# A change to a kernel

A Trainium2 kernel in Tile. Each change is traced through the code before it is run; then its result is given, and at the end why.

## The inputs

From the reference program:

~~~python
kernel_name = 'mk_seq_postln_d4_jaxref_r8_78e143'
~~~

The reference program's inputs, by name, type and shape:

~~~text
L0_attn_x: float32 [1, 1024, 256]
L0_attn_Wq: float32 [256, 2048]
L0_attn_Wk: float32 [256, 512]
L0_attn_Wv: float32 [256, 512]
L0_attn_Wo: float32 [2048, 256]
L0_attn_lam: float32 [16]
L0_ffn_Wr: float32 [256, 8]
L0_ffn_Wg: float32 [8, 256, 256]
L0_ffn_Wu: float32 [8, 256, 256]
L0_ffn_Wd: float32 [8, 256, 256]
L1_attn_Wq: float32 [256, 2048]
L1_attn_bq: float32 [2048]
L1_attn_Wk: float32 [256, 2048]
L1_attn_bk: float32 [2048]
L1_attn_Wv: float32 [256, 2048]
L1_attn_bv: float32 [2048]
L1_attn_Wo: float32 [2048, 256]
L1_attn_bo: float32 [256]
L1_ffn_w_gate_up: float32 [2048, 256]
L1_ffn_w_proj: float32 [256, 1024]
L2_attn_W_qkv: float32 [768, 256]
L2_attn_W_proj: float32 [256, 256]
L2_ffn_gate_W_packed: int32 [2048, 128]
L2_ffn_gate_scales: float32 [2048, 8]
L2_ffn_up_W_packed: int32 [2048, 128]
L2_ffn_up_scales: float32 [2048, 8]
L2_ffn_down_W_packed: int32 [256, 1024]
L2_ffn_down_scales: float32 [256, 64]
L3_attn_Wq: float32 [2048, 256]
L3_attn_Wk: float32 [512, 256]
L3_attn_Wv: float32 [512, 256]
L3_attn_Wo: float32 [256, 2048]
L3_attn_q_scale: float32 [128]
L3_attn_k_scale: float32 [128]
L3_ffn_router_w: float32 [64, 256]
L3_ffn_gate_up_proj: float32 [64, 128, 256]
L3_ffn_down_proj: float32 [64, 256, 64]
L3_ffn_shared_gate_w: float32 [64, 256]
L3_ffn_shared_up_w: float32 [64, 256]
L3_ffn_shared_down_w: float32 [256, 64]
L3_ffn_shared_expert_gate_w: float32 [1, 256]
~~~

## The kernel

This version passes the check below. Parts that the changes do not touch are left out, as marked.

~~~python
import math
from itertools import chain
from contextlib import ExitStack, contextmanager
import ml_dtypes
import numpy as np
import concourse.bass as bass
import concourse.tile as tile
from concourse import mybir
from concourse._compat import with_exitstack
from concourse.bass_types import dram_disjoint_views
from concourse.masks import make_causal_mask, make_identity
F32 = mybir.dt.float32
# ... lines 13 to 19 left out
P = 128
T = 1024
NT = T // P
D = 256
NC = D // P
HALF = 512
PAD = 64
NEG = -1e30
LN_EPS = 1e-5
E3 = 64
K3 = 8
REGION = T
ROW = D + 2 * K3 + E3
ALWAYS, MOST = 12, 60
class Kit:
    def __init__(self, ctx, tc):
        self.tc, self.nc = tc, tc.nc
        self.count = 0
        sizes = {
            "const": 1, "state": 1, "w": 10, "st": 16,
        }
        self.pools = {
            n: ctx.enter_context(tc.tile_pool(name=n, bufs=b)) for n, b in sizes.items()
        }
        self.later = []
        self.scattering = False
        self.pools["dram"] = ctx.enter_context(
            tc.tile_pool(name="dram", bufs=1, space=bass.MemoryType.DRAM)
        )
        self.constants()
    @contextmanager
    def scope(self, wide=2, **sizes):
        with ExitStack() as ctx:
            for n, b in sizes.items():
                self.pools[n] = ctx.enter_context(
                    self.tc.tile_pool(name=f"{n}_{self.count}", bufs=b, reuse_waits="tile")
# ... lines 56 to 66 left out
    def tile(self, pool, shape, dtype=F32, tag=None, bufs=None):
        self.count += 1
        tag = tag or pool
        return self.pools[pool].tile(
            list(shape), dtype, tag=tag, name=f"{tag}_{self.count}", bufs=bufs
        )
    def wide(self):
        return self.tile("wide", [P, 2 * HALF])
    def bank(self):
        return self.tile("bank", [P, HALF])
    def weights(self, shape, source):
        t = self.tile("w", shape)
        self.nc.sync.dma_start(out=t, in_=source)
        return t
# ... lines 81 to 114 left out
        self.xT = self.tile("state", [P, NC, PAD + T], tag="xT")
# ... lines 116 to 124 left out
    def in_order(self, transfers=False):
        e = mybir.EngineType
        engines = {e.PE, e.Activation, e.DVE, e.Pool}
        return self.tc.manual_schedule(engines=engines | {e.SP} if transfers else engines)
    def xcols(self, c, lo, n):
        return self.xT[:, c, PAD + lo : PAD + lo + n]
    def project(self, out, weight, lo, n):
        for c in range(NC):
            self.nc.tensor.matmul(
                out, lhsT=weight(c), rhs=self.xcols(c, lo, n), start=c == 0, stop=c == NC - 1
            )
    def project_rows(self, out, weight, lo, n=P):
# ... lines 137 to 141 left out
        ps = self.bank()
# ... lines 143 to 149 left out
        ps = ps.rearrange("p (c n) -> p c n", c=NC)
# ... lines 151 to 158 left out
        for half in range(2):
            self.norm_half(half)
    def norm_half(self, half):
        tiles = range(4 * half, 4 * half + 4)
# ... lines 163 to 208 left out
        probs = self.tile("p4", [P, 2 * HALF])
# ... lines 210 to 219 left out
        for lo in range(0, n, HALF):
# ... lines 221 to 232 left out
    def ffn(self, chunks, count, hidden, before=iter(()), lag=LAG):
        nc = self.nc
        acc = [self.wide() for _ in range(NC)]
        held = {}
        def add_up(i, half):
            size, gate, up, down, more = held[i] if half == 0 else held.pop(i)
# ... lines 239 to 261 left out
    def add_ffn(self, acc, half, scale=None):
        nc = self.nc
        yT = [self.tile("p4", [P, HALF]) for _ in range(NC)]
# ... lines 265 to 281 left out
class Pair:
    def __init__(self, k, blocks, on_pe=False):
        self.k, self.blocks, self.on_pe = k, blocks, on_pe
        self.width = 32 * sum(blocks)
        n = min(n for n in k.pt_bufs if n >= sum(blocks))
        self.pt = k.tile("pt", [P, 4, n * 32], tag=f"pt{n}", bufs=k.pt_bufs[n])
    def columns(self, slot):
        lo = 32 * self.blocks[0] if slot else 0
        return slice(lo, lo + 32 * self.blocks[slot])
    def turn(self, probs, slot):
        k, n = self.k, self.blocks[slot] * P
        if slot == 0:
            self.turned = k.tile("turned", [P, k.turned])[:, : 4 * self.width]
        squares = self.turned.rearrange("p (b r) -> p b r", b=4)[:, :, self.columns(slot)]
        k.nc.vector.transpose(
            squares.rearrange("p b (k q) -> p b k q", q=32),
            probs[:, :n].rearrange("p (k i b) -> p b k i", b=4, i=32),
        )
        if slot == 1:
            for a in range(4):
                k.nc.sync.dma_start(
                    out=self.pt[:, a, : self.width],
                    in_=self.turned[a * 32 : a * 32 + 32, :].rearrange("i (b r) -> i b r", b=4),
                )
# ... lines 306 to 308 left out
        for lo in range(0, blocks, 4):
# ... lines 310 to 319 left out
    def values(self, out, value, b, last):
        first = b >= self.blocks[0]
        lo = 32 * self.blocks[0] if first else 0
        rhs = self.pt[:, :, lo + b * 32 : lo + b * 32 + 32]
        if not first:
            rhs = self.pt[:, :, : 64 * self.blocks[0]].rearrange("p a (s r) -> p s a r", s=2)
            rhs = rhs[:, :, :, b * 32 : b * 32 + 32]
        out = out[:, P:] if first else out
        self.k.nc.tensor.matmul(
            out.rearrange("p (a q) -> p a q", q=32) if first
            else out.rearrange("p (s a q) -> p s a q", s=2, q=32),
            lhsT=value, rhs=rhs, start=b == 0, stop=last,
# ... lines 332 to 334 left out
class Pipe:
    lag = 5
    depth = 1
    def __init__(self, k, base, slope, more):
        self.k, self.base, self.slope, self.more = k, base, slope, more
        self.pairs = 0
        self.soon = []
        self.turning = []
        self.first, self.rest, self.queued, self.left = [], [], [], 0.0
# ... lines 344 to 366 stand in the diff
            if pair.on_pe:
                self.turning.append(pair.turn_on_pe(probs, slot))
            else:
                pair.turn(probs, slot)
        for waiting in self.soon, self.queued:
            for q in waiting:
                q[0] -= 1
            while waiting and waiting[0][0] <= 0:
                self.rest.append(waiting.pop(0)[1])
    def turn_on(self):
        measure = next(self.turning[0], None)
        if measure is None:
            self.turning.pop(0)
        return measure or 0.0
    def step(self):
        while self.rest:
            measure = next(self.rest[0], None)
            if measure is not None:
                return measure
            self.rest.pop(0)
    def reach(self, pairs):
        while self.pairs < pairs:
            self.left -= self.step()
    def fill(self, beat=None):
# ... lines 391 to 398 stand in the diff
                self.left -= measure
                since += measure
            if beat and since > BEAT:
                since = 0.0
# ... lines 403 to 412 stand in the diff
    nc = k.nc
    k.near, k.near_first = (k.tile("mask", [P, 2, P], BF16, tag=n) for n in ("near", "near_first"))
    mask = k.tile("mask", [P, P])
    for h in range(2):
        rows = slice(h * 64, h * 64 + 64)
        nc.gpsimd.memset(mask, 0.0)
        for first in range(2):
            sides = ((h * 64 - 1, 1, -1), (PAD - h * 64, -1, 1))
            for base, step, mult in ((-PAD, 1, 0),) if first else sides:
# ... lines 422 to 425 left out
            for b in range(2):
                if first == 0:
                    nc.gpsimd.tensor_copy(k.near[rows, b], mask[rows])
                if first == 0 or b == 0:
                    nc.gpsimd.tensor_copy(k.near_first[rows, b], mask[rows])
    k.same = k.tile("mask", [P, P], BF16, tag="same")
# ... lines 432 to 437 left out
def attn0(k, a):
# ... lines 439 to 464 left out
    def rotated(weight, half, first, second, scale):
        parts = []
# ... lines 467 to 486 left out
    def operands(g, half):
# ... lines 488 to 493 left out
        if heads:
            cols = slice(PAD + half * HALF, PAD + (half + 1) * HALF)
            own = [slice(j * 64, j * 64 + 64) for j in range(2)]
# ... lines 497 to 520 left out
    k.moe_rows = k.tile("dram", [T, D], tag="moe_rows")
# ... lines 522 to 538 left out
        ps = k.bank()[:, :16].rearrange("p (t e) -> p t e", t=2)
# ... lines 540 to 559 left out
        ps = k.bank()
# ... lines 561 to 572 left out
        for _ in operands(*runs[0]):
            pass
        units = [(g, t) for g in range(4) for t in range(NT)]
# ... lines 576 to 648 left out
    by = total.rearrange("p (r f b) -> p r f b", r=2, f=2)
    factor, sums, norm = (st[:, 2 + i, :4].rearrange("p (r b) -> p r b", r=2) for i in range(3))
# ... lines 651 to 667 left out
    norm = st[:, 4, :4]
# ... lines 669 to 679 left out
    for at in range(4):
# ... lines 681 to 715 left out
    gu = k.tile("gu", [P, 8, NC, 512])
    wd = k.tile("wd", [P, 8, NC, D])
    rows = k.moe_rows
    results = k.tile("dram", [blocks * P, D], tag="moe_results")
# ... lines 720 to 729 left out
        return k.tile("route", shape, dtype)
    before, all_ones = (k.tile("route", [P, P], BF16, tag=n, bufs=1) for n in ("before", "ones"))
# ... lines 732 to 736 left out
    count = k.tile("route", [P, P], I32, tag="count", bufs=1)
    nc.gpsimd.iota(count, pattern=[[1, P]], base=0, channel_multiplier=0)
    cols = k.tile("route", [P, P], tag="cols", bufs=1)
    nc.gpsimd.tensor_copy(cols, count)
    part = k.tile("route", [P, 1], I32, tag="part", bufs=1)
    nc.gpsimd.iota(part, pattern=[[1, 1]], base=0, channel_multiplier=1)
    place = k.tile("route", [P, 1], tag="place", bufs=1)
    nc.gpsimd.tensor_copy(place, part)
    mine = k.tile("route", [P, 2, NT, 8], tag="mine", bufs=1)
# ... lines 746 to 765 left out
    sums = [small([P, 16]) for _ in range(4)]
# ... lines 767 to 769 left out
    for i, by in enumerate((1, 2, 4)):
# ... lines 771 to 774 left out
    at = k.tile("route", [P, NT, 8], tag="at", bufs=1)
# ... lines 776 to 782 left out
    slot = small([P, 2 * NT])
    nc.vector.tensor_reduce(slot, mine.rearrange("p k t e -> p (k t) e"), axis=AX.X, op=ALU.add)
    slots = k.tile("const", [P, 2 * NT], I32, tag="slots")
    nc.vector.tensor_copy(slots, slot)
    column, block = small([P, 2 * NT], I32), small([P, 2 * NT], I32)
    nc.vector.tensor_scalar(column, slots, 127, None, ALU.bitwise_and)
    nc.vector.tensor_scalar(block, slots, 7, None, ALU.logical_shift_right)
    is_column = k.tile("route", [P, 2 * NT, P], BF16, tag="is_column", bufs=1)
    is_block = k.tile("route", [P, 2, NT, 2, blocks], BF16, tag="is_block", bufs=1)
    hit = k.tile("route", [P, 2, NT, blocks], tag="hit", bufs=1)
# ... lines 793 to 803 left out
    ps = k.bank()[:, : 2 * blocks].rearrange("p (i b) -> p i b", i=2)
# ... lines 805 to 814 left out
    passed = k.tile("route", [P, blocks, 7], tag="passed", bufs=1)
# ... lines 816 to 821 left out
    experts = k.tile("route", [P, blocks], I32, tag="experts", bufs=1)
# ... lines 823 to 825 left out
    tokens = k.tile("route", [P, blocks], I32, tag="tokens", bufs=1)
# ... lines 827 to 838 left out
        ps = k.bank()[:, :D]
# ... lines 840 to 843 left out
        xTs[b] = k.tile("xT", [P, NC, P])
        nc.vector.tensor_copy(xTs[b], two_transposes(taken_rows.pop(b)))
    def hidden(b):
        e = nc.tensor.value_load(experts[0:1, b : b + 1], min_val=0, max_val=7)
        ps, x = k.bank(), xTs.pop(b)
        for c in range(NC):
            nc.tensor.matmul(
                ps, lhsT=x[:, c, :], rhs=gu[:, bass.ds(e, 1), c, :],
                start=c == 0, stop=c == NC - 1,
            )
        s, h = k.tile("s", [P, D]), k.tile("h", [P, D])
        nc.scalar.activation(s, ps[:, :D], AF.Silu)
        nc.vector.scalar_tensor_tensor(h, s, 7.0, ps[:, D:], ALU.min, ALU.mult)
        hs[b] = e, h
    def turned_hidden(b):
        e, h = hs.pop(b)
        hTs[b] = e, k.tile("hT", [P, NC, P])
# ... lines 861 to 863 left out
        ps = k.bank()[:, :D]
# ... lines 865 to 889 left out
def attn1(k, a):
# ... lines 891 to 918 left out
    for _ in load(0):
# ... lines 920 to 925 left out
        ps = k.bank()[:, :256]
        k.project(ps, lambda c: wq[j // 4][:, c, (j % 4) * P : (j % 4 + 1) * P], g * 256, 256)
        out = queries[g].rearrange("p h (t j) -> p h t j", j=16)[:, :, :, j]
        ps = ps.rearrange("p (h t) -> p h t", h=4)
        nc.scalar.activation(out, ps, AF.Identity, bias=scaled_bq[:, j : j + 1], scale=scale)
# ... lines 931 to 933 left out
        ps, at = k.bank(), 4 * g + h
# ... lines 935 to 941 left out
        ps = k.bank()
# ... lines 943 to 961 left out
        while piece not in done:
# ... lines 963 to 977 left out
    units = [(g, h, half, s) for g in range(4) for h in range(4) for half in range(2) for s in range(4)]
# ... lines 979 to 991 left out
    def attend(g, h, half, pair, units):
        count = 4 * half + 2 * pair + 2
        ensure(make_values, g, count - 1)
        out = k.bank()[:, : 2 * P]
        for b in range(count):
            last = b == count - 1
# ... lines 998 to 1002 left out
        at = 4 * g + h
# ... lines 1004 to 1011 left out
    results, slots, prob = k.moe
# ... lines 1013 to 1024 left out
        at = t % 4
# ... lines 1026 to 1030 left out
    beside, now = ffn2_weights(k, a), [0, 0]
    pipe = Pipe(k, 1.85, 0.36, more)
    with k.in_order(transfers=True):
        for t in range(NT):
            two = k.tile("ot", [P, 2, D])
# ... lines 1036 to 1038 left out
        for t, count in ((0, 0), (2, 3), (4, 4), (6, 5)):
# ... lines 1040 to 1046 left out
        for count, (g, h, half, s) in enumerate(units):
# ... lines 1048 to 1071 left out
        for _ in pipe.drain():
            pass
        for _ in beside:
# ... lines 1075 to 1088 left out
    ps = k.bank()
    nc.tensor.matmul(ps, lhsT=k.blocks, rhs=size, start=True, stop=True)
# ... lines 1091 to 1099 left out
def ffn1_weights(k, a):
    k.ternary = []
    for j in range(2):
        for n in ("gate", "up", "down"):
            k.ternary.append(k.tile("dram", [P, 2, HALF], BF16, tag=f"ternary_{n}{j}"))
            for i in range(2):
                out = k.ternary[-1][:, i, :]
                if n == "down":
                    at = (4 * j + 2 * i) * P
                    rows = a["L1_ffn_w_proj"][at : at + 2 * P, :]
                    rows = rows.rearrange("(n p) h -> p n h", p=P)
                    yield ternary(k, rows, [P, 2, D], out)
                else:
# ... lines 1113 to 1134 stand in the diff
        for c in range(NC):
            for i, part in enumerate(xs):
                nc.tensor.matmul(
                    out, lhsT=weight[:, c, :], rhs=part[:, c, lo : lo + HALF],
                    start=c == i == 0, stop=c == i == 1,
                )
    def add_up(i, half):
        gate, up, down = tiles[i // 4 * 3 : i // 4 * 3 + 3]
        cols = slice(i % 4 * P, (i % 4 + 1) * P)
        down = down.rearrange("p a (b h) -> p (a b) h", b=2)[:, i % 4, :]
        g, u = k.bank(), k.bank()
        project(g, gate[:, :, cols], half * HALF)
        project(u, up[:, :, cols], half * HALF)
        s, h, square = (k.tile("t2", [P, HALF]) for _ in range(3))
        nc.scalar.activation(s, g, AF.Silu)
        nc.vector.tensor_tensor(h, s, u, ALU.mult)
        parts = [k.tile("t2", [P, HALF], F32R) for _ in range(2)]
        k.split2(h, *parts)
        total = squares[:, half * HALF : (half + 1) * HALF]
        if i == 0:
            nc.gpsimd.tensor_tensor(total, h, h, ALU.mult)
# ... lines 1156 to 1161 stand in the diff
                    acc[m][:, half * HALF : (half + 1) * HALF],
                    lhsT=down[:, m * P : (m + 1) * P], rhs=part,
                    start=i == n == 0, stop=i == 7 and n == 1,
                )
    def finish(half):
        ps = k.bank()[:, :4]
        for i in range(4):
            at = (4 * half + i) * P
            nc.tensor.matmul(
                ps[:, i : i + 1], lhsT=squares[:, at : at + P], rhs=k.ones, start=True, stop=True
            )
        norm = k.rsqrt(ps, 4, float(np.finfo(np.float32).eps), 1.0 / 1024)
        k.add_ffn(acc, half, norm)
    for i in range(8 + k.LAG):
# ... lines 1176 to 1179 left out
        if i == 7:
            finish(0)
    finish(1)
def attn2(k, a):
    nc = k.nc
    wq, wk, wv = (
        k.weights([P, NC, D], a[n].rearrange("(c p) f -> p c f", p=P))
# ... lines 1187 to 1223 left out
    found, ready = {}, set()
    projected, parts, placed, whole = {}, {}, {}, set()
    def project(*what):
        n, c, half = what
        projected[what] = k.bank()
        k.project(
            projected[what], lambda i: (wq, wk)[n][:, i, c * P : (c + 1) * P], half * HALF, HALF
        )
    def split_high(*what):
        parts[what] = [k.tile("parts", [P, HALF], F32R) for _ in range(2)]
# ... lines 1234 to 1246 left out
        ps = placed[n, ch, half] = k.wide().rearrange("p (i n) -> p i n", i=2)
# ... lines 1248 to 1275 left out
                to = k.tile("dram", [P, 4, HALF], tag=f"rows_{n}{c}")
# ... lines 1277 to 1282 left out
        for _ in range(3):
# ... lines 1284 to 1310 left out
        assert (ch, half) in ready
# ... lines 1312 to 1342 left out
        ps = k.wide()[:, :HALF]
        for s in range(4):
            nc.tensor.transpose(ps[:, s * P : (s + 1) * P], top[:, s, :], k.ident)
        high = k.tile("parts", [P, HALF], F32R, tag="high", bufs=1)
        tall = k.tile("parts", [P, HALF], F32R, tag="tall", bufs=2)
        nc.scalar.activation(high, ps, AF.Copy, scale=sides)
# ... lines 1349 to 1358 left out
        before = None
# ... lines 1360 to 1392 left out
        sums = k.tile("ot", [P, HALF])
# ... lines 1394 to 1400 left out
        for _ in range(4):
# ... lines 1402 to 1408 left out
        for _ in range(4):
            yield
        ps = k.wide()[:, :HALF]
        nc.tensor.matmul(ps, lhsT=pick, rhs=sums, start=True, stop=True)
# ... lines 1413 to 1423 left out
        for _ in range(2):
# ... lines 1425 to 1441 left out
        sums, inv = k.tile("ot", [P, HALF]), k.tile("ot", [P, HALF])
        outs.append(sums)
        nc.scalar.copy(sums, out)
        ps = k.bank()
        nc.tensor.matmul(ps, lhsT=pick, rhs=sums, start=True, stop=True)
# ... lines 1447 to 1455 left out
    with k.in_order():
        units = [(ch, half) for half in range(2) for ch in range(4)]
# ... lines 1458 to 1475 left out
        for _ in range(2):
# ... lines 1477 to 1494 left out
        beside = in_turn(second_half(), value_rows(1))
        for _ in range(3):
# ... lines 1497 to 1499 left out
        for ch, half in units:
# ... lines 1501 to 1518 left out
def ffn2_weights(k, a):
    nc = k.nc
    k.dequantized = []
    work = [(j, n) for j in range(4) for n in ("gate", "up", "down")]
# ... lines 1523 to 1550 left out
    for at, (j, n) in enumerate(work):
        after = work[at + 1] if at + 1 < len(work) else None
        k.dequantized.append(k.tile("dram", [P, 2, HALF], tag=f"decoded_{n}{j}"))
# ... lines 1554 to 1578 left out
                scales = load_scales(*after)
            yield
def ffn2(k, a):
# ... lines 1582 to 1588 stand in the diff
            down = down.rearrange("p i (n h) -> p i n h", n=2)
            for n in range(2):
                for i in range(2):
                    units = slice(n * 256 + i, (n + 1) * 256, 2)
                    yield (
                        P, lambda c, w=gate, s=units: w[:, c, s],
                        lambda c, w=up, s=units: w[:, c, s], down[:, i, n, :], None,
                    )
    def hidden(g, u, half, more):
        t, h = (k.tile("t2", [P, HALF]) for _ in range(2))
        nc.scalar.activation(t, g, AF.Square)
        nc.vector.tensor_scalar(t, t, 0.044715, 1.0, ALU.mult, ALU.add)
        nc.vector.tensor_tensor(t, g, t, ALU.mult)
        nc.scalar.activation(t, t, AF.Tanh, scale=0.7978845608028654)
        nc.vector.scalar_tensor_tensor(h, t, 1.0, g, ALU.add, ALU.mult)
        nc.vector.scalar_tensor_tensor(h, h, 0.5, u, ALU.mult, ALU.mult)
        return h
    k.ffn(chunks(), 16, hidden)
def attn3(k, a):
# ... lines 1608 to 1612 left out
    wk, wv = (
        k.weights([P, NC, 512], a[n].rearrange("(c p) f -> p c f", p=P))
# ... lines 1615 to 1627 left out
    for _ in load(0):
# ... lines 1629 to 1632 left out
    before, all_ones = (
        book[:, n : n + 64].bitcast(BF16) for n in (202, 266)
    )
    k.book, k.base, k.gate = book, base, book[:, 330:338]
# ... lines 1637 to 1643 left out
    def close(t, n, rstd=None):
        at = t % 4
# ... lines 1646 to 1648 left out
        work = k.tile("w", [P, 2 * HALF])
# ... lines 1650 to 1664 left out
        ps = k.bank()[:, : NC * n * P].rearrange("p (c n) -> p c n", c=NC)
# ... lines 1666 to 1684 left out
        low, total, inv, gate = (st[:, i, :] for i in range(4))
# ... lines 1686 to 1794 left out
    def make_factors(g, half):
        sums, ps = added.pop((g, half)), k.bank()
# ... lines 1797 to 1829 left out
    def more():
# ... lines 1831 to 1874 left out
    with k.in_order(transfers=True):
        for at, (g, b) in enumerate(turns):
# ... lines 1877 to 1887 left out
            if True:
                ensure(make_factors, g, b // 4)
                for h in range(4):
                    if h % 2 == 0:
                        pipe.reach(at * 2 + h // 2 - 4)
                        pair = Pair(k, (b + 1, b + 1), on_pe=(g, h) == (3, 2))
                    pipe.unit(
# ... lines 1895 to 1907 left out
            close_on()
        k.drained = True
        while k.closing or sending:
# ... lines 1911 to 1919 stand in the diff
            for half in range(2):
                self.k.nc.tensor.matmul(
                    ps[64 * half : 64 * half + 64, :],
                    lhsT=self.gate_up[:, c, 64 * j : 64 * j + 64],
                    rhs=self.k.xcols(c, half * HALF, HALF), start=c == 0, stop=c == NC - 1,
                )
        return ps
    def gate(self):
        self.k.nc.scalar.activation(self.h, self.project(0), AF.Silu)
    def up(self):
        self.k.nc.vector.tensor_tensor(self.h, self.h, self.project(1), ALU.mult)
    def add(self):
        k = self.k
        for t in range(4):
            ys = k.wide()
            for half in range(2):
                rows = slice(64 * half, 64 * half + 64)
                k.nc.tensor.matmul(
                    ys[:, half * HALF : half * HALF + D],
                    lhsT=self.h[rows, t * P : (t + 1) * P], rhs=self.down[rows, :],
                    start=True, stop=True,
                )
            for half in range(2):
                at = 4 * half + t
                k.nc.vector.scalar_tensor_tensor(
                    k.x[:, at, :], ys[:, half * HALF : half * HALF + D], k.gate[:, at : at + 1],
                    k.x[:, at, :], ALU.mult, ALU.add,
                )
def more_blocks(k, ids, column):
    nc = k.nc
    def small(shape, dtype=F32):
        return k.tile("route", shape, dtype)
    sums = [small([P, 32 + E3]) for _ in range(2)]
    for t in sums:
        nc.vector.memset(t[:, :32], 0.0)
    many, number, count = small([P, E3], I32), small([P, E3]), small([P, E3])
    nc.vector.tensor_scalar(many, k.base, -98.0, None, ALU.add)
    nc.vector.scalar_tensor_tensor(count, ids, -float(REGION), many, ALU.mult, ALU.add)
    nc.vector.tensor_scalar(many, count, 0.0, None, ALU.max)
    nc.vector.tensor_scalar(many, many, 5, None, ALU.logical_shift_right)
    nc.vector.tensor_copy(number, many)
    nc.vector.tensor_copy(sums[0][:, 32:], number)
    for i, by in enumerate((1, 2, 4, 8, 16, 32)):
        a, b = sums[i % 2], sums[1 - i % 2]
        nc.vector.tensor_tensor(b[:, 32:], a[:, 32:], a[:, 32 - by : 32 + E3 - by], ALU.add)
    ends = sums[0][:, 32:]
    shape = [P, 2, E3]
    passed = k.tile("route", shape, tag="passed", bufs=1)
    columns = k.tile("two", [P, 2])
# ... lines 1969 to 1974 left out
    expert, start, held, row = (k.tile("two", [P, 2]) for _ in range(4))
# ... lines 1976 to 1990 left out
    where = k.tile("route", [1, 64, 8], I32, tag="where", bufs=1)
# ... lines 1992 to 2003 left out
    keys = k.tile("route", [P, 64], tag="keys", bufs=1)
    nc.vector.tensor_copy(keys, ps)
    longest = k.tile("route", [1, 1], I32, tag="longest", bufs=1)
    nc.vector.tensor_copy(longest, ends[:1, E3 - 1 :])
    odd, sides = small([P, 64], I32), k.tile("route", [P, 64, 2], tag="sides", bufs=1)
    nc.vector.tensor_copy(odd, keys)
    nc.vector.tensor_scalar(odd, odd, 1, None, ALU.bitwise_and)
    nc.vector.tensor_copy(sides[:, :, 1], odd)
    nc.vector.tensor_scalar(sides[:, :, 0], sides[:, :, 1], 0.0, None, ALU.is_equal)
# ... lines 2013 to 2022 stand in the diff
    gu = k.tile("gu", [P, 32, 2, NC, P])
    wd = k.tile("wd", [P, 32, D])
    def weights_for(lo):
        for n in (lo, lo + 2):
            nc.sync.dma_start(
                out=gu[:, n : n + 2].rearrange("p e h c n -> p (e h c n)"),
                in_=a["L3_ffn_gate_up"][:, n * 512 : (n + 2) * 512],
            )
        nc.sync.dma_start(
# ... lines 2032 to 2038 stand in the diff
    regions = k.table.rearrange("(e r) w -> e r w", r=REGION)
    rows, few, xTs, hs, found = {}, {}, {}, {}, {}
    def load(group):
        kind, g = group
        xr = rows[group] = k.tile("xr", [P, 4, ROW])
        if kind == "own":
            step = 4 if g else 2
            for lo in range(0, 4, step):
                at = 4 * g + lo
                nc.sync.dma_start(
# ... lines 2049 to 2056 stand in the diff
            _, at = nc.values_load_multi_w_load_instructions(
                where[:, q, :4], engines=[mybir.EngineType.SP], min_val=0,
                max_val=E3 * REGION - 32,
                skip_runtime_bounds_check_because="they are clamped where they are made",
            )
            for j in range(4):
                nc.sync.dma_start(
                    out=xr[32 * j : 32 * j + 32, i, :], in_=k.table[bass.ds(at[j], 32), :]
                )
    def fetch(unit):
        (kind, g), i = unit
        if kind == "own":
            return
        q = 2 * g + i
        first, second = few[q] = [k.tile("w", [P, 4, D]) for _ in range(2)]
        ids_of = {}
        for e in (mybir.EngineType.DVE, mybir.EngineType.Activation):
            _, ids_of[e] = nc.values_load_multi_w_load_instructions(
                where[:, q, 4:], engines=[e], min_val=0, max_val=E3 - 1,
                skip_runtime_bounds_check_because="they are clamped where they are made",
            )
        for j, e in enumerate(ids_of[mybir.EngineType.DVE]):
            nc.vector.tensor_copy(
                first[:, j, :],
                gu.rearrange("p g h c n -> p (g h) (c n)")[:, bass.ds(e, 1), :].rearrange(
                    "p o n -> p (o n)"
                ),
            )
        for j, e in enumerate(ids_of[mybir.EngineType.Activation]):
            pair = (e >> 1).with_bounds(min_val=0, max_val=E3 // 2 - 1)
            nc.scalar.copy(
                second[:, j, :], wd[:, bass.ds(pair, 1), :].rearrange("p o n -> p (o n)")
            )
    def find(group):
        kind, g = group
        n = 4 if kind == "own" else 2
        xr = rows[group][:, :n, :]
        here = slice(n * g, n * g + n)
        mine = ids[:, here] if kind == "own" else keys[:, here]
        waste = (spare if kind == "own" else spare[:, E3:])[:, here]
        eq = k.tile("sel", [P, n, K3])
        at, off, index = (k.tile("sel", [P, n]) for _ in range(3))
        index = index.bitcast(I32)
        nc.vector.tensor_tensor(
            eq, xr[:, :, D : D + K3].bitcast(I32),
            mine.unsqueeze(2).to_broadcast([P, n, K3]), ALU.is_equal,
        )
        nc.vector.tensor_tensor(eq, xr[:, :, D + K3 : D + 2 * K3], eq, ALU.mult)
        nc.vector.tensor_reduce(at, eq, axis=AX.X, op=ALU.add)
        nc.vector.scalar_tensor_tensor(off, at, 0.0, waste, ALU.is_equal, ALU.mult)
        nc.vector.scalar_tensor_tensor(index, at, -1.0, off, ALU.add, ALU.add)
        combs = xr[:, :, D + 2 * K3 :]
        if kind == "own":
            scales = [combs[:, i, n * g + i : n * g + i + 1] for i in range(n)]
        else:
            shape = [P, n, E3]
            picked, scale = k.tile("picked", shape), k.tile("sel", [P, n])
            nc.vector.tensor_tensor(
                picked, ids.unsqueeze(1).to_broadcast(shape),
                mine.unsqueeze(2).to_broadcast(shape), ALU.is_equal,
            )
            nc.vector.tensor_tensor(picked, picked, combs, ALU.mult)
            nc.vector.tensor_reduce(scale, picked, axis=AX.X, op=ALU.add)
            scales = [scale[:, i : i + 1] for i in range(n)]
        found[group] = index, scales
    def turn(unit):
        (kind, g), i = unit
        n = 2 if kind == "own" else 1
        xr = rows[kind, g][:, n * i : n * i + n, :]
        ps = k.bank()[:, : NC * n * P].rearrange("p (c h n) -> p c h n", c=NC, h=n)
        for c in range(NC):
            for h in range(n):
                nc.tensor.transpose(ps[:, c, h, :], xr[:, h, c * P : (c + 1) * P], k.ident)
        xTs[unit] = k.tile("xT", [P, NC, 2, P])
        nc.vector.tensor_copy(xTs[unit][:, :, :n, :], ps)
    def hidden(unit):
        (kind, g), i = unit
        xT, ps = xTs.pop(unit), k.bank()
        if kind == "own":
            for way in range(2):
                for c in range(NC):
                    for e in range(2):
                        nc.tensor.matmul(
                            ps[64 * e : 64 * e + 64, way * P : (way + 1) * P],
                            lhsT=gu[:, 2 * g + i, e, c, 64 * way : 64 * way + 64],
                            rhs=xT[:, c, e, :], start=c == 0, stop=c == NC - 1,
                        )
            s = k.tile("s", [P, P])
            hs[unit] = k.tile("hT", [P, P])
            nc.scalar.activation(s, ps[:, :P], AF.Silu)
            nc.vector.tensor_tensor(hs[unit], s, ps[:, P : 2 * P], ALU.mult)
            return
        h = hs[unit] = k.tile("h", [P, 2, 64])
        ps = ps[:, :P]
        for c in range(NC):
            for j in range(4):
                part = slice(32 * j, 32 * j + 32)
                nc.tensor.matmul(
                    ps[part, :], lhsT=xT[:, c, 0, part],
                    rhs=few[2 * g + i][0][:, j, c * P : (c + 1) * P],
                    start=c == 0, stop=c == NC - 1,
                )
        s = k.tile("s", [P, 2, 64])[:, 0, :]
        nc.scalar.activation(s, ps[:, :64], AF.Silu)
        for r in range(2):
            nc.vector.scalar_tensor_tensor(
                h[:, r, :], s, sides[:, 2 * g + i, r : r + 1], ps[:, 64:], ALU.mult, ALU.mult
            )
    def turn_hidden(unit):
# ... lines 2166 to 2169 left out
        hs[unit] = k.tile("hT", [P, P])
        nc.scalar.copy(hs[unit], ps)
    def down(unit):
        (kind, g), i = unit
        hT, ys, yt = hs.pop(unit), k.wide(), k.tile("y", [P, 2, D])
        index, scales = found[kind, g]
        halves = [slice(64 * h, 64 * h + 64) for h in range(2)]
        ys = ys.rearrange("p (r n) -> p r n", r=2)
        if kind == "own":
            for h, half in enumerate(halves):
                nc.tensor.matmul(
                    ys[:, h, :D], lhsT=hT[half, :], rhs=wd[half, 2 * g + i, :],
                    start=True, stop=True,
                )
            for h in range(2):
                at = 2 * i + h
                nc.scalar.activation(
                    yt[:, h, :], ys[:, h, :D], AF.Copy, scale=scales[at]
# ... lines 2188 to 2190 left out
        for j in range(4):
            part = slice(32 * j, 32 * j + 32)
            nc.tensor.matmul(
                ys[part, 0, :D], lhsT=hT[:, part], rhs=few[2 * g + i][1][:, j, :],
                start=True, stop=True,
            )
# ... lines 2197 to 2223 stand in the diff
                    turn_hidden(unit)
            for unit in units[at - 2 : at - 1] if at > 1 else ():
# ... lines 2226 to 2243 stand in the diff
    def load(t, lo=0, n=K3):
        if lo == 0:
# ... lines 2246 to 2256 stand in the diff
        for n in range(K3 + 1):
            nc.tensor.matmul(
                y, lhsT=k.ident, rhs=rs[t][:, n - 1, :] if n else k.x[:, t, :], start=n == 0,
                stop=n == K3,
            )
    def measure(t):
        six, two = k.tile("st", [P, 6]), k.tile("st", [P, 2])
        nc.vector.bn_stats(six, ys[t])
        nc.vector.bn_aggr(two, six)
        root = k.tile("st", [P, 1])
        nc.scalar.activation(root, two[:, 1:], AF.Sqrt, bias=k.eps[LN_EPS])
        stats[t], roots[t] = two, root
    def finish(t):
        root, shift, z = roots[t], k.tile("st", [P, 1]), k.tile("z", [P, D])
        nc.vector.reciprocal(root, root)
        nc.vector.scalar_tensor_tensor(shift, stats[t][:, :1], -1.0, root, ALU.mult, ALU.mult)
        nc.scalar.activation(z, ys[t], AF.Identity, bias=shift, scale=root)
        nc.sync.dma_start(out=k.out[t * P : (t + 1) * P, :], in_=z)
    with k.in_order(transfers=True):
        for t in range(NT - 1):
# ... lines 2277 to 2315 stand in the diff
def four_layers(ctx: ExitStack, tc: tile.TileContext, a, out):
    k = Kit(ctx, tc)
    k.out = out
    nc = tc.nc
    nc.sync.dma_start(out=k.x, in_=a["L0_attn_x"].rearrange("(t p) d -> p t d", p=P))
    for stage in STAGES:
        with k.scope(**SCOPES[stage]):
            mine = {ffn0: (), attn1: (), ffn1: (), ffn2: (), attn2: (0, 2), attn3: (0, 2), ffn3: (), add_results: ()}
# ... lines 2324 to 2335 left out
def laid_out(inputs):
# ... lines 2337 to 2362 left out
    gate_up = a.pop("L3_ffn_gate_up_proj").reshape(32, 2, 2, 64, NC, P)
    a["L3_ffn_gate_up"] = gate_up.transpose(5, 0, 1, 4, 2, 3).reshape(P, 64 * D)
    lane = np.arange(P, dtype=np.float32)[:, None]
    experts = np.arange(E3, dtype=np.float32)[None, :]
# ... lines 2367 to 2374 left out
    down = a.pop("L3_ffn_down_proj").transpose(0, 2, 1)
# ... lines 2376 to 2395 left out
~~~

## The check

Each version is built for the chip and then run in the instruction-level simulator with its race detector on. The run must end, and the outputs must be finite and agree with the reference within bounds. A version can fail by a data race, a semaphore race, a deadlock, NaN or inf, wrong values, a read of memory that it has not written, or a refusal by the build. The simulator fills memory that was never written with NaN and refuses most reads of bytes that still belong to an earlier tile. Tile gives a tile its slot at its first write; tiles of one tag take their slots in the order in which the code first writes them, while other ready work may be reordered; a deadlock over slots is found when the kernel is built. The race detector takes semaphore waits and drains, with what follows from them, as order. Queue order serves between TensorE's matmuls and transposes, except in the row-tile case below; on another engine it does not order a compute instruction's write after an earlier compute instruction's read, whatever the distance. It also counts as data races, when nothing orders them, two engines on one PSUM bank and 32-partition quadrant, reads included; two matmuls from different row tiles of one tiling mode into one bank and quadrant; and two Pool instructions in which different Q7 cores both read or both write the same 16 partitions, the cores being counted from each operand's start partition. A wait on an engine's compute instruction covers its earlier compute instructions. Most reads of SBUF or PSUM bytes last written under another tensor's name are refused, padding included.

## Change 1, to the kernel above

~~~diff
--- before.py
+++ after.py
@@ -344,23 +344,26 @@
     def then(self, steps):
         self.queued.append([self.lag, steps])
     def unit(self, query, key, blocks, pair, slot, scale=None, masked=False):
-        k = self.k
-        before = self.norm()
+        k, ready = self.k, len(self.first) >= self.depth
+        self.turn_all()
+        if self.depth == 1:
+            self.norm()
+        before = self.first.pop(0) if ready else None
         sc = k.scores(query, key, blocks * P, masked)
         probs, inv = k.exp_scores(sc, blocks * P, scale, masked)
+        self.norm()
         self.first.append([(probs, blocks * P, inv), pair, slot, False])
         self.turn(before)
         self.left = max(self.left, -self.base) + self.base + (self.slope - P * COLUMN) * blocks
-    def norm(self):
+    def turn_all(self):
         while self.turning:
             self.left -= self.turn_on()
-        full = len(self.first) >= self.depth
-        for at, unit in enumerate(self.first):
-            if not unit[3] and (at == 0 and full or unit[1].on_pe):
+    def norm(self):
+        for unit in self.first:
+            if not unit[3]:
                 self.k.norm_probs(*unit[0])
                 unit[3] = True
         self.k.catch_up()
-        return self.first.pop(0) if full else None
     def turn(self, before):
         if before:
             (probs, _, _), pair, slot, _ = before
@@ -391,8 +394,7 @@
         since = 0.0
         while self.left > 0:
             measure = self.step() or self.more()
-            while self.turning:
-                self.left -= self.turn_on()
+            self.turn_all()
             if measure is None:
                 self.left = 0.0
             else:
@@ -403,10 +405,9 @@
                 beat()
     def drain(self):
         while self.first or self.queued or self.rest or self.soon:
-            self.depth = min(self.depth, len(self.first)) or 1
-            self.turn(self.norm() if self.first else None)
-            while self.turning:
-                self.turn_on()
+            self.norm()
+            self.turn(self.first.pop(0) if self.first else None)
+            self.turn_all()
             while self.step():
                 yield
 def window_masks(k):
@@ -1113,22 +1114,26 @@
                     at = (j + (2 if n == "up" else 0)) * 512
                     rows = a["L1_ffn_w_gate_up"][i * P : (i + 1) * P, at : at + 512]
                     yield ternary(k, rows, [P, 512], out)
-def clear_rows(k, experts):
+def clear_rows(k):
     k.table = k.tile("dram", [E3 * REGION, ROW], tag="table")
     k.places = dram_disjoint_views(k.table, NT * K3)
-    zero = k.tile("zero", [P, REGION // P * ROW])
-    k.nc.gpsimd.memset(zero, 0.0)
-    for e in experts:
+    k.uncleared = list(range(E3))
+def clear_more(k, zero, count):
+    for e in k.uncleared[:count]:
         rows = k.table[e * REGION : (e + 1) * REGION, :]
         k.nc.gpsimd.dma_start(
             out=rows.rearrange("(p r) w -> p (r w)", p=P), in_=zero
         )
+    del k.uncleared[:count]
 def ffn1(k, a):
     nc = k.nc
     tiles = [k.reload(t, F32R) for t in k.ternary]
     xs = [k.tile("parts", [P, NC, T], F32R) for _ in range(2)]
     for t in range(0, NT, 2):
         k.transpose_two(t, parts=xs)
+    clear_rows(k)
+    zero = k.tile("zero", [P, REGION // P * ROW])
+    nc.gpsimd.memset(zero, 0.0)
     squares = k.tile("p4", [P, T])
     acc = [k.wide() for _ in range(NC)]
     def project(out, weight, lo):
@@ -1156,6 +1161,7 @@
         else:
             nc.scalar.activation(square, h, AF.Square)
             nc.gpsimd.tensor_tensor(total, total, square, ALU.add)
+            clear_more(k, zero, 1)
         for m in range(NC):
             for n, part in enumerate(parts):
                 nc.tensor.matmul(
@@ -1582,7 +1588,9 @@
     nc = k.nc
     for t in (4, 6):
         k.transpose_two(t, split=True)
-    clear_rows(k, range(E3))
+    zero = k.tile("zero", [P, REGION // P * ROW])
+    nc.gpsimd.memset(zero, 0.0)
+    clear_more(k, zero, E3)
     def chunks():
         for j in range(4):
             gate, up, down = (k.reload(t) for t in k.dequantized[3 * j : 3 * j + 3])
@@ -1911,9 +1919,9 @@
             close_on()
         k.scattering = False
 class Shared:
-    def __init__(self, k, gate_up, down):
-        self.k, self.gate_up, self.down = k, gate_up, down
-        self.h = k.tile("shared", [P, HALF])
+    def __init__(self, k, work):
+        self.k, self.down, self.h = k, work[:, D : 2 * D], work[:, HALF:]
+        self.gate_up = work[:, :D].rearrange("p (c f) -> p c f", c=NC)
     def project(self, j):
         ps = self.k.bank()
         for c in range(NC):
@@ -2013,10 +2021,15 @@
     return where, keys, sides, longest
 def ffn3(k, a):
     nc = k.nc
-    shared = k.weights([P, NC, P], a["L3_ffn_shared_gate_up"].rearrange("(c p) f -> p c f", p=P))
-    shared_down = k.tile("w", [P, D])
+    shared = k.tile("w", [P, 2 * HALF])
+    nc.sync.dma_start(
+        out=shared[:, :D].rearrange("p (c f) -> p c f", c=NC),
+        in_=a["L3_ffn_shared_gate_up"].rearrange("(c p) f -> p c f", p=P),
+    )
     for half in range(2):
-        nc.sync.dma_start(out=shared_down[64 * half : 64 * half + 64, :], in_=a["L3_ffn_shared_down"])
+        nc.sync.dma_start(
+            out=shared[64 * half : 64 * half + 64, D : 2 * D], in_=a["L3_ffn_shared_down"]
+        )
     table = k.tile("route", [P, E3 + 1 + E3 + MOST], tag="table", bufs=1)
     nc.sync.dma_start(out=table, in_=a["L3_ffn_table"])
     ids, column, spare = table[:, :E3], table[:, E3 : E3 + 1], table[:, E3 + 1 :]
@@ -2032,7 +2045,7 @@
             out=wd[:, lo : lo + 4],
             in_=a["L3_ffn_down"][lo * P : (lo + 4) * P, :].rearrange("(e p) n -> p e n", p=P),
         )
-    for lo in range(0, 24, 4):
+    for lo in range(0, 16, 4):
         weights_for(lo)
     results = k.results = k.tile("dram", [NT * P * K3 + (E3 + MOST) * P, D], tag="results")
     views = dram_disjoint_views(results, E3 + MOST)
@@ -2049,8 +2062,8 @@
                     out=xr[:, lo : lo + step, :],
                     in_=regions[at : at + step, :P, :].rearrange("e p w -> p e w"),
                 )
-            if g in (1, 3):
-                weights_for(22 + 2 * g)
+            if 1 < g < 6:
+                weights_for(8 + 4 * g)
             return
         for i in range(2):
             q = 2 * g + i
@@ -2197,27 +2210,26 @@
         nc.scalar.activation(yt[:, 0, :], ys[:, 0, :D], AF.Copy, scale=scales[i])
         k.scatter(views, index[:, i : i + 1], yt[:, 0, :])
     AHEAD = 2
-    def run(groups):
+    def run(groups, early=2):
         units = [(group, i) for group in groups for i in range(2)]
         for group in groups[:AHEAD]:
             load(group)
-        for unit in units[:2]:
+        for unit in units[:early]:
             fetch(unit)
         turn(units[0])
-        hidden(units[0])
-        find(units[0][0])
         for at in range(len(units) + 2):
             if at % 2 == 0 and at // 2 + AHEAD < len(groups):
                 load(groups[at // 2 + AHEAD])
-            if at + 2 < len(units):
-                fetch(units[at + 2])
+            if at + early < len(units):
+                fetch(units[at + early])
             if at + 1 < len(units):
                 turn(units[at + 1])
-            if 0 < at < len(units):
+            if at < len(units):
                 if at % 2 == 0:
                     find(units[at][0])
                 hidden(units[at])
-            for unit in units[at - 1 : at] if at else ():
+            own = [unit for unit in units[:1] if unit[0][0] == "own"]
+            for unit in own if at == 0 else [unit for unit in units[at - 1 : at] if unit not in own]:
                 if unit[0][0] == "own":
                     down(unit)
                 else:
@@ -2226,18 +2238,19 @@
                 if unit[0][0] != "own":
                     down(unit)
     with k.in_order(transfers=True):
-        shared = Shared(k, shared, shared_down)
+        shared = Shared(k, shared)
         where, keys, sides, longest = more_blocks(k, ids, column)
         shared.gate()
         own = [((g + 0.5) / 16, ("own", g)) for g in range(16)]
         more = [((9 * (g + 0.5) / (ALWAYS // 2) + 7) / 16, ("more", g)) for g in range(ALWAYS // 2)]
         run([group for _, group in sorted(own + more)])
-        shared.up()
-        shared.add()
     many = nc.values_load(longest, min_val=0, max_val=4 * MOST)
     with k.tc.If(many > 4 * ALWAYS):
         with k.in_order(transfers=True):
-            run([("more", g) for g in range(ALWAYS // 2, MOST // 2)])
+            run([("more", g) for g in range(ALWAYS // 2, MOST // 2)], 1)
+    with k.in_order(transfers=True):
+        shared.up()
+        shared.add()
 def add_results(k, a):
     nc = k.nc
     rs, ys, stats, roots = {}, {}, {}, {}
@@ -2246,11 +2259,11 @@
             rs[t] = k.tile("r", [P, K3, D])
         source = k.results[t * P * K3 : (t + 1) * P * K3, :].rearrange("(p r) d -> p r d", r=K3)
         nc.sync.dma_start(out=rs[t][:, lo : lo + n, :], in_=source[:, lo : lo + n, :])
-    def sums(t, e):
+    def sums(t):
         r, y = rs[t], k.x[:, t, :]
         for n in (4, 2, 1):
-            e.tensor_tensor(r[:, :n, :], r[:, :n, :], r[:, n : 2 * n, :], ALU.add)
-        e.tensor_tensor(y, r[:, 0, :], y, ALU.add)
+            nc.vector.tensor_tensor(r[:, :n, :], r[:, :n, :], r[:, n : 2 * n, :], ALU.add)
+        nc.vector.tensor_tensor(y, r[:, 0, :], y, ALU.add)
         ys[t] = y
     def sums_on_pe(t):
         y = ys[t] = k.bank()[:, :D]
@@ -2277,39 +2290,27 @@
             load(t)
         for lo, n in ((0, 4), (4, 2), (6, 2)):
             load(NT - 1, lo, n)
-        for t in (1, 4, 7):
+        for t in (1, 3, 5, 7):
             sums_on_pe(t)
-        for t in (2, 5):
-            sums(t, nc.gpsimd)
-        sums(0, nc.vector)
-        measure(0)
-        measure(1)
-        finish(0)
-        sums(3, nc.vector)
-        finish(1)
-        measure(2)
-        measure(3)
-        finish(2)
-        finish(3)
-        measure(4)
-        sums(6, nc.vector)
-        finish(4)
-        measure(6)
-        measure(5)
-        finish(6)
-        measure(7)
-        finish(5)
-        finish(7)
+        last = None
+        for t in (0, 2, 1, 4, 3, 6, 5, 7):
+            if t % 2 == 0:
+                sums(t)
+            measure(t)
+            if last is not None:
+                finish(last)
+            last = t
+        finish(last)
 STAGES = (attn0, ffn0, attn1, ffn1, attn2, ffn2, attn3, ffn3, add_results)
 SCOPES = {
     attn0: dict(wide=2, mask=1, rope=1, k=6, v=16, q=4, t=4, e=3, diff=4, turned=2, pt=3, ot=3),
     ffn0: dict(wide=0, gu=1, wd=1, route=8, rows=6, xT=3, s=3, h=3, hT=3, y=4, prep=1),
     attn1: dict(q=2, k=5, v=11, pt=2, p4=2, turned=2, ot=7, bv=1, prep=1),
-    ffn1: dict(p4=4, t2=15, parts=2),
+    ffn1: dict(p4=4, t2=15, parts=2, zero=1),
     attn2: dict(wide=3, q=4, k=4, v=2, pt=3, ot=6, tops=2, parts=6),
     ffn2: dict(p4=3, t2=8, zero=1),
     attn3: dict(q=12, k=4, v=8, pt=2, p4=4, turned=2, ot=3, t2=4),
-    ffn3: dict(gu=1, wd=1, route=6, two=5, shared=1, xr=4, xT=2, sel=12, picked=1, s=2, h=2, hT=3, y=5),
+    ffn3: dict(gu=1, wd=1, route=6, two=5, xr=4, xT=2, sel=12, picked=1, s=2, h=2, hT=3, y=5),
     add_results: dict(r=8, z=8),
 }
 @with_exitstack
~~~

### Trace

1. Hunks in order.
 - `Pipe.unit`, `norm`, `turn_all`, `drain`: order of norming, popping and turning over `first`; pools p4, st, pt.
 - `clear_rows` splits into a table maker and `clear_more`; DRAM `table`, list `uncleared`.
 - `ffn1` gains a `zero` tile [P, 2688], a memset and one clear per `add_up` with i > 0.
 - `ffn2` gets its own `zero` and clears the rest.
 - `Shared` packs gate_up, down and h into one `w` tile [P, 1024].
 - `ffn3`: static weights for 0..15, the others from `load`.
 - `run`: `early`, first `own` unit downed at once. The `If` uses `early=1`; `up` and `add` move after it.
 - `add_results`: four tiles summed on PE, four on VectorE.
 - `SCOPES`: zero=1 for ffn1, `shared` gone from ffn3.

2. Pipe, depth 1. Is a unit ever turned before it is normed? Unit A: `ready` false, norm on nothing, scores, exp, second norm on nothing, append. Unit B: `ready` true, `if self.depth == 1: self.norm()` norms A, pop A, scores B, exp B, append B, `self.turn(before)` turns A. Order as before; only an additional `catch_up` call appears, after the exp.

3. Pipe, depth 2. A is appended raw. At B, `ready` is false; after exp B, `self.norm()` norms A, then B is appended raw. At C, A is popped already normed, `norm` then norms B. Depth 3 goes the same way. A popped unit was normed during an earlier `unit` call, because `for unit in self.first` covers everything. At depth 2, A, B and C hold three probs; at depth 3 four. attn3 has p4=4. The depth actually set for attn3 is left out, as is the body of `catch_up`, which now runs after the exp for depth above 1; nothing printed makes the new scores depend on it.

4. Drain: `norm()` norms all, then `turn(self.first.pop(0) if self.first else None)`. With [B, C]: first trip turns B, the second turns C, later trips pass None and count down `soon` and `queued`. `turn_all` finishes PE turning. Each pair gets slots 0 and 1 in order. The loop ends as before.

5. Clearing. Is every expert region cleared once before attn3 scatters? `k.uncleared` has 64. In ffn1, i = 1..7 over two halves gives 14 calls of count 1: experts 0..13. `del k.uncleared[:count]` removes each after its DMA. ffn2 calls `clear_more(k, zero, E3)`: the slice gives the remaining 50, experts 14..63. STAGES puts ffn1 before ffn2 and ffn2 before attn3. 14 + 50 = 64 closes it. `places` is still made on the table before any clear, as before.

6. Who writes `zero`? `nc.gpsimd.memset(zero, 0.0)` covers 8*336 = 2688 columns in each stage before the first DMA. The table region of one expert is 1024*336 = 128*2688 elements, matching. The read of `zero` by a DMA completes asynchronously, and Tile puts its wait on the release. The `zero` pool exists in both scopes.

7. Space for ffn1: p4 4*4096 = 16384, t2 15*2048 = 30720, parts 2*8192 = 16384, zero 10752: 74240 bytes. ffn3's gu alone is 32*2*2*128*4 = 65536 and wd 32768, over the same permanent pools. So ffn1 stays well under a stage that is known to fit.

8. Shared. Do the sections overlap? gate_up is columns 0..255 (c=2, f=128), down 256..511, h 512..1023, which is [P, HALF]. The DMAs write `shared[:, :D]` and both 64-row halves of `D : 2 * D`. h is written whole by the Silu of `gate` before `up` reads it. The base partitions in `add` are unchanged. No unwritten byte is read.

9. `w` slots, ten. The packed tile lives through the `If`. In the main run, more groups sort at 7.75, 9.25, 10.75, 12.25, 13.75, 15.25 against own at n+0.5, so never two adjacent. The window at-2..at+2 then holds at most 3 more units, 6 tiles, plus 1. In the `If` all units are "more": with `early=1`, `fetch(units[at + 1])` occurs while at-2, at-1, at live, so 4 units, 8 tiles, plus shared: 9. With early=2 it would be 11, a deadlock; the argument `1` avoids that.

10. Are the units all fetched with early=1? Before the loop unit 0; at=0 fetches 1; at=46 fetches 47 of 48; at=47 stops. `hidden(at)` finds its `few` entry each time.

11. Weights. Static lo = 0, 4, 8, 12. `if 1 < g < 6` gives 16, 20, 24, 28 for g=2..5, all 32 pairs. Loads: groups 0 and 1 first, own 2 at at=0, own 3 at at=2, own 4 at at=4, own 5 at at=6. Own 8 reads pair 16 at unit 18 or later. The dynamic reads `bass.ds(e, 1)` may touch any pair: the first more group is index 8, unit 16, fetched at at=14, after at=6. No dynamic read precedes the writes.

12. Run loop start. at=0: load group 2, `turn(units[1])`, find group 0, hidden 0, down 0. xT holds units 0 and 1, two slots, and the turn of unit 2 comes at at=1 after hidden 0 popped its tile. down 0 needs `found`, written by find just above. At at=1 `unit not in own` filters unit 0, so it is not downed twice. at=2 downs unit 1. For the more-run `own` is empty: at=0 nothing, at=1 turn_hidden 0, at=2 down 0. The last trips are at = len and len+1, serving the last unit.

13. xr, four slots: at even at, loading group at/2+2 while at/2-1 is still used by scales of unit at-1: four groups. At at=0 only three. sel: find takes at most 5 per group; the index of a group is used by trip 2g+3 and the second find after it begins at 2g+4. Closed.

14. `up` and `add` after the `If`: h and xT are untouched inside it, and x is read only by add_results afterwards. Tile's dependency on k.x orders that. `up` reads one PSUM input and one SBUF input, legal for VectorE.

15. add_results. PE sums hold banks for 1, 3, 5, 7 at once. Four single banks are needed; default `wide=2` takes four of eight, leaving four if the left-out lines give `bank` the rest. Even with three, the question would be whether PE t=7 waits on finish(1): DVE and ACT do not need t=7 for that, so there is no cycle. All groups are start at n=0, stop at n=8, in separate banks.

16. The loop order 0,2,1,4,3,6,5,7 measures each tile and finishes the previous; `finish(last)` closes 7. Each finish follows its measure. DVE measure(2) precedes reciprocal(0), ACT sqrt(2) precedes identity(0): no cross wait. st: four tiles per tile index, two indices live, 16 slots. Even tiles are summed before measure. r=8 and z=8 cover all.

17. Weighing: no fault met. The riskiest new access is the `w` tile kept across the `If`, closed by `run([...], 1)` with nine of ten slots; next come the later weight loads, closed by own 5 at at=6 against the first dynamic fetch at at=14. Residual risk lies in unseen `catch_up` and attn3's depth. The forecast is a pass.

Verdict before the run: it passes the check (chance of passing: 84 in 100).

### Result

The version deadlocked.

~~~text
DeadlockException: Deadlock detected!
Tile w_3989_16671 (needed by I-16614, BassTileConditionalBlock from kernel.py::2248) is waiting for a slot of tag 'w' of pool 'w' (bufs=10); only 2 of that tag's slots are held (by w_2583_10659, w_3485_14317), but this control-flow block can't start until as many are free as its body uses.
If the tiles on a line above must be live at the same time, raise bufs= for their tag or give some of them another tag.
  line 2393, in kernel: with tile.TileContext(nc) as tc:
~~~

## Trying a fix

The message says that the conditional block of `with k.tc.If(many > 4 * ALWAYS):` cannot start: `w` has 10 slots, w_2583_10659 and w_3485_14317 hold 2, and the body asks for more than the other 8. The change moved `shared.up()` and `shared.add()` behind the block. `add` reads `self.down` and `self.h`, now in the packed `w` tile, and `k.gate`, a slice of attn3's `book`, likely the older `w` tile. Both readers must follow a block that waits for those slots, so neither can release. Step 9 counted one held tile and nine needed. A repair has to leave the slots to the body: finishing the shared work before the block releases both tiles, whatever slot count the body reserves. A larger `bufs` would rest on that unprinted count.

~~~diff
--- before.py
+++ after.py
@@ -2245,11 +2245,10 @@
         more = [((9 * (g + 0.5) / (ALWAYS // 2) + 7) / 16, ("more", g)) for g in range(ALWAYS // 2)]
         run([group for _, group in sorted(own + more)])
+        shared.up()
+        shared.add()
     many = nc.values_load(longest, min_val=0, max_val=4 * MOST)
     with k.tc.If(many > 4 * ALWAYS):
         with k.in_order(transfers=True):
             run([("more", g) for g in range(ALWAYS // 2, MOST // 2)], 1)
-    with k.in_order(transfers=True):
-        shared.up()
-        shared.add()
 def add_results(k, a):
     nc = k.nc
~~~

The last reads of the packed tile and of `k.gate` now precede the block, as in the version that passed, so all ten `w` slots can come free for it. The packed tile, `early=1` and the other parts of the change stay. The main run holds at most six fetched tiles beside the two long-lived ones, eight of ten. What remains is a fault hidden by the build stop, such as the fourth bank held in `add_results` or the pipe order in attn3; that risk is small. Chance of passing: 87 in 100.

The patched version passed the check.

The run confirms that ending the shared work before the `If` frees enough `w` slots; the patched version was not run on a chip. It cures the fault and gives up only the placement of `up` and `add` behind the block. The link of `book` to `w` was a guess at left-out lines. A separate tag for the tiles of `fetch` is another place to mend, untested.

## Why change 1 failed

The rule that decides comes from the message: the block "can't start until as many are free as its body uses". A tile whose last reader must follow the block keeps its slot across it, whatever instruction inside the block would first want that slot. The body's demand is counted as a whole, before it starts.

The kernel before the change had both calls in front of the block, so no tile of the shared expert outlived it.

On a chip. The build stops while the instructions are being ordered, so no program exists and nothing reaches a chip.

The trace in hindsight. Step 9 went wrong: "8 tiles, plus shared: 9". It treated the `If` like straight code, where slots rotate and the peak of live tiles decides. Whether the block as a whole can get its slots while a tile outlives it was not asked. The count also left out a second holder, likely the tile behind `k.gate`.

Its remark "With early=2 it would be 11, a deadlock" was a hand count that keeps each `first` until `down`, though `hidden` reads it last. With each `first` let go after `hidden`, the live tiles at `early=2` are three `first` and five `second`, 8 in all, and at `early=1` two and four, 6 in all. Even 6 beside two held tiles is within ten, yet the failing version deadlocked, so a peak of live tiles does not settle the matter. The argument `1` did not save it.

Step 14 checked only data: "h and xT are untouched inside it". That was true, but it passed over what keeping h alive costs. Step 17 named the right access as riskiest and closed it with the false count. The moved calls and the tag `w` shared by `Shared` and `fetch` were all printed.

To carry over. When a change moves a tile's last reader behind a `tc.If`, list every tile of that tag held across the block, those behind views such as `k.gate` included, and check whether the body allocates from the same tag. The block needs its slots free before it starts, so a peak-of-live count inside it does not clear the change.
